# A change to a kernel

A Trainium2 kernel in raw Bass. Each change is traced through the code before it is run; then its result is given, and at the end why.

## The inputs

From the reference program:

~~~python
kernel_name = 'mk_vit_tower_cls_d1_tok_img1024_r4_911b40'
~~~

The reference program's inputs, by name, type and shape:

~~~text
x: float32 [32, 3, 256, 256]
cls_tok: float32 [1, 1, 256]
L0_tok_scharr: float32 [2, 1, 3, 3]
L0_attn_W1: float32 [256, 1024]
L0_attn_b1: float32 [1024]
L0_attn_W2: float32 [256, 256]
L0_attn_b2: float32 [256]
L0_attn_gamma: float32 [256]
L0_attn_beta: float32 [256]
L0_ffn_r1_w: float32 [128, 262]
L0_ffn_r1_b: float32 [128]
L0_ffn_r2_w: float32 [32, 128]
L0_ffn_w_up: float32 [32, 1024, 256]
L0_ffn_w_down: float32 [32, 256, 512]
L0_ffn_a_up: float32 [16, 256, 256]
L0_ffn_a_down: float32 [16, 256, 128]
~~~

## The kernel

This version passes the check below. Parts that the changes do not touch are left out, as marked.

~~~python
from contextlib import ExitStack
import numpy as np
import concourse.bass as bass
from concourse import mybir
P = 128
C3 = 3
D = 256
R = 256
S = R + 1
H = 16
DH = D // H
NE = 32
HID = 128
NST = 8
INTER = 512
# ... lines 16 to 22 stand in the diff
OOB = 1 << 20
CI = 0
CSH = CI + 128
CMK = CSH + 192
CMV = CMK + 256
CBE = CMV + 512
CLE = CBE + 128
CIE = CLE + 128
CSB = CIE + 32
# ... lines 32 to 44 stand in the diff
    c = np.zeros((P, NC_), np.float32)
    p = np.arange(P)
    c[:, CI:CI + 128] = np.eye(128)
    for dy in range(3):
# ... lines 49 to 61 left out
    c[:, CIE:CIE + 32] = np.arange(32) - 64
    c[:, CSB] = e * SLOTS - 1 - OOB
    jn = nb // 4
    for t in range(nb):
        c[t, CTK + t // jn] = 1
        c[t, CTJ + t % jn] = 1
# ... lines 68 to 85 stand in the diff
    f32, f32r, bf16, i32 = mybir.dt.float32, mybir.dt.float32r, mybir.dt.bfloat16, mybir.dt.int32
    ALU, ACT, AX = mybir.AluOpType, mybir.ActivationFunctionType, mybir.AxisListType
    NT = 2 * NB
    NTOK = NB * S
    JN = NB // 4
    CH = JN * S
    ctx = ExitStack()
    with ctx:
        names = set()
        def sb(name, shape, dt=f32):
            return ctx.enter_context(nc.sbuf_tensor(name, shape, dt))
        def sem(name):
            assert name not in names
            names.add(name)
# ... lines 100 to 106 stand in the diff
        ident = cst[:, CI:CI + 128]
        stats8 = sb("stats8", [P, 2, NST])
        n05 = sb("n05", [P, 6])
        r1b_c = sb("r1b_c", [P, 1])
        r2w_sb = sb("r2w_sb", [P, NE])
        slot_token = sb("slot_token", [P, 3 * NE], i32)
        pre_cls = sb("pre_cls", [P, P])
        ph1 = ExitStack()
        def s1(name, shape, dt=f32):
            return ph1.enter_context(nc.sbuf_tensor(name, shape, dt))
# ... lines 117 to 139 left out
        spare = s1("spare", [1, 1])
        sq = s1("sq", [P, 2, 2])
        ps_s = [ctx.enter_context(nc.psum_tensor(f"ps_s{i}", [P, 2, 2, D], f32)) for i in range(2)]
        ps_av = [ctx.enter_context(nc.psum_tensor(f"ps_av{i}", [P, 512], f32)) for i in range(2)]
        ps_f = [ctx.enter_context(nc.psum_tensor(f"ps_f{i}", [P, 512], f32)) for i in range(2)]
        def wait(eng, s, value):
            if isinstance(value, int) and value <= 0:
                return
            eng.wait_ge(s, value)
        def mm3(o, lhs, rhs, first, last):
            lh, ll = lhs
            rh, rl = rhs
            nc.tensor.matmul(o, lh, rh, start=first, stop=False)
            nc.tensor.matmul(o, ll, rh, start=False, stop=False)
            return nc.tensor.matmul(o, lh, rl, start=False, stop=last)
# ... lines 155 to 172 left out
        fill = staging.enter_context(nc.sbuf_tensor("fill", [P, 3, ROW], f32))
        loaded, r1s_loaded, filled = sem("loaded"), sem("r1s_loaded"), sem("filled")
        su_dve, su_act, su_pool, su_pe = sem("su_dve"), sem("su_act"), sem("su_pool"), sem("su_pe")
        with nc.Block() as block:
            loads = [
                (cst[:, :], consts), (w1f, w1.rearrange("(k p) n -> p k n", p=P)), (w2f, w2.rearrange("(k p) n -> p k n", p=P)),
                (r1f, r1w.rearrange("(k p) n -> p k n", p=P)), (tapf, taps), (gbf, gb), (b2f, b2), (clsf, cls_rows),
                (b1uv_sb[:, :], b1uv), (b1qk_sb[:, :], b1qk), (r1b_c[:, :], r1b), (r2w_sb[:, :], r2w),
            ]
            @block.sync
            def _(sp):
# ... lines 184 to 190 stand in the diff
                sp.dma_start(r1st[0:6, :], r1s).then_inc(r1s_loaded, 16)
                sp.wait_ge(r1s_loaded, 16)
            @block.gpsimd
            def _(pool):
# ... lines 195 to 209 left out
            def _(dve):
                tally = [0]
                def link(ins):
                    tally[0] += 1
                    ins.then_inc(su_dve, 1)
                    dve.wait_ge(su_dve, tally[0])
                dve.wait_ge(loaded, 16 * len(loads))
# ... lines 217 to 223 stand in the diff
                link(nc.vector.tensor_scalar(clsn, clsf, mv["z"][:, 0, 0:1], rs["z"][:, 0:1], ALU.subtract, ALU.mult))
                for kt in range(2):
                    nc.vector.tensor_scalar(betaf[:, kt, :], ident, 0.0, gbf[:, 2 + kt:3 + kt], ALU.mult, ALU.add)
                    last = nc.vector.tensor_scalar(w2g[:, kt, :], w2f[:, kt, :], gbf[:, kt:kt + 1], None, ALU.mult)
# ... lines 228 to 296 left out
            def _(act):
# ... lines 298 to 304 left out
                nc.scalar.activation(sccf[0:32, :], ps_av[1][0:32, 0:16], ACT.Silu).then_inc(su_act, 1)
# ... lines 306 to 333 left out
        xf = s1("xf", [P, 2, D])
# ... lines 335 to 337 left out
        x_loaded, gray_a, gray_sum, gray_hi, gray_split = (sem(n) for n in ("x_loaded", "gray_a", "gray_sum", "gray_hi", "gray_split"))
        halo_loaded, conv_done, abs_done, h0_done, h0b_done = (sem(n) for n in ("halo_loaded", "conv_done", "abs_done", "h0_done", "h0b_done"))
        stat_a, ve_a, rs_a, xn_done, xt_ps, xt_hi, xt_done = (sem(n) for n in ("stat_a", "ve_a", "rs_a", "xn_done", "xt_ps", "xt_hi", "xt_done"))
        qk_ps, qk_act, qk_hi, qk_lo, stacked, uv_ps, uv_sum, uv_act = (sem(n) for n in ("qk_ps", "qk_act", "qk_hi", "qk_lo", "stacked", "uv_ps", "uv_sum", "uv_act"))
        cls_ps, cls_act, cls_hi, cls_ready, scores, attn, av_ps, av_out = (sem(n) for n in ("cls_ps", "cls_act", "cls_hi", "cls_ready", "scores", "attn", "av_ps", "av_out"))
        va_done, va_sum, crow_done, crow_out, avt_ps, y_done = (sem(n) for n in ("va_done", "va_sum", "crow_done", "crow_out", "avt_ps", "y_done"))
        stat_z, ve_z, rs_z, z_done, zt_ps, zt_hi, zt_done, w2_ps, h2_done, h2_out = (sem(n) for n in ("stat_z", "ve_z", "rs_z", "z_done", "zt_ps", "zt_hi", "zt_done", "w2_ps", "h2_done", "h2_out"))
        stat_h, ve_h, rs_h, xf_done, xf_out, axf_done = (sem(n) for n in ("stat_h", "ve_h", "rs_h", "xf_done", "xf_out", "axf_done"))
# ... lines 346 to 388 left out
        def _(pe):
# ... lines 390 to 408 left out
            def proj_qk(n, m, kind, unit):
# ... lines 410 to 412 left out
                for a in range(2):
                    col = 512 + 256 * kind + 128 * a
# ... lines 415 to 471 left out
            def body(n, r):
# ... lines 473 to 551 left out
        def _(act):
            def body(n, r):
# ... lines 554 to 594 left out
                if has(gm):
                    act.wait_ge(x_loaded, 32 * (gm + 1))
                    wait(act, gray_split, gm)
                    nc.scalar.activation(g[:, :, :], xb[:, :, 0, :], ACT.Copy,
                                         scale=float(np.float32(GRAY[0]) / 2)).then_inc(gray_a, 1)
# ... lines 600 to 631 left out
        def _(dve):
# ... lines 633 to 651 left out
            def body(n, r):
# ... lines 653 to 748 left out
                if has(d):
                    dve.wait_ge(rs_h, d + 1)
                    wait(dve, xft_ps, d)
                    wait(dve, xf_out, 32 * d)
# ... lines 753 to 758 left out
                    nc.vector.tensor_scalar(sq[:, :, 0:1], mv["x"][:, :, 1:2], float(D) / (D - 1), None, ALU.mult).then_inc(mean_sq, 1)
# ... lines 760 to 763 left out
                if has(c):
                    av_read(2)
                    wait(dve, crow_out, 16 * c)
                    nc.vector.tensor_copy(crow[0:1, :], ps_av[0][0:1, 256:512]).then_inc(crow_done, 1)
# ... lines 768 to 773 left out
                if has(d):
# ... lines 775 to 780 left out
                    nc.vector.tensor_scalar(stats8[:, :, 4:5], sq[:, :, 1:2], float(D) ** 0.5, None, ALU.mult).then_inc(st_done, 1)
            steps(dve, body)
        @block.gpsimd
        def _(pool):
# ... lines 785 to 787 left out
            def body(n, r):
                a, b, c, d, e = n + 2, n + 1, n, n - 1, n - 2
                if has(d):
                    wait(pool, z_done, d)
                    rsqrt("z", ve_z, rs_z, d)
                if has(c):
                    pool.wait_ge(va_done, c + 1)
                    wait(pool, av_ps, av_count(c - 1, 2))
                    nc.gpsimd.tensor_tensor(va2[:, :], va[:, 0, :], va[:, 1, :], ALU.add).then_inc(va_sum, 1)
                if has(b):
                    for kind in range(2):
                        pool.wait_ge(qk_hi, 2 * b + kind + 1)
                        nc.gpsimd.tensor_tensor(qkl[:, 2 * kind:2 * kind + 2, :], qk[:, 2 * kind:2 * kind + 2, :],
                                                qkh[:, 2 * kind:2 * kind + 2, :].bitcast(f32), ALU.subtract).then_inc(qk_lo, 1)
                if has(a):
                    wait(pool, xn_done, a)
                    rsqrt("a", ve_a, rs_a, a)
                    pool.wait_ge(h0_done, a + 1)
                    wait(pool, h2_done, a - 3)
                    nc.gpsimd.tensor_tensor(h0b[(r + 2) % 4][:, :, :], h0[:, :, :],
                                            bias2[:, :].unsqueeze(1).to_broadcast([P, 2, D]), ALU.add).then_inc(h0b_done, 1)
                if has(d):
                    wait(pool, xf_done, d)
                    rsqrt("h", ve_h, rs_h, d)
                    pool.wait_ge(var_sq, d + 1)
                    nc.gpsimd.tensor_tensor(sq[:, :, :], sq[:, :, :], n05[:, 2:6].rearrange("p (a b) -> p a b", a=2),
                                            ALU.pow).then_inc(sq_root, 1)
            steps(pool, body)
        @block.sync
        def _(sp):
# ... lines 818 to 822 left out
            def body(n, r):
                a, b, c, d, e, gm = n + 2, n + 1, n, n - 1, n - 2, n + 3
                if isinstance(n, int) and n == -3:
                    load_x(0)
                nx = n + 4
                if has(nx) and (not isinstance(nx, int) or nx > 0):
                    load_x(nx)
                if has(b):
                    for kind, (dst, slots) in enumerate(((qs, "hhl"), (ks, "hlh"))):
                        sp.wait_ge(qk_hi, 2 * b + kind + 1)
                        sp.wait_ge(qk_lo, 2 * b + kind + 1)
                        for a2 in range(2):
                            for s, part in enumerate(slots):
                                row = 48 * a2 + 16 * s
                                o = dst[(r + 1) % 2]
                                o = o[row:row + 16, :, :] if kind == 0 else o[row:row + 16, a2, :, :]
                                sp.dma_start(o.bitcast(f32), (qkh if part == "h" else qkl)[:, 2 * kind + a2, :].bitcast(f32)).then_inc(stacked, 16)
                if has(gm):
                    wait(sp, conv_done, 2 * gm)
                    sp.wait_ge(gray_split, gm + 1)
                    for out_ap, in_ap in (
                        (halo[1:66, 0:8:2, 1:257], ghl[0:65, :, :]),
                        (halo[0:65, 1:8:2, 1:257], ghl[63:128, :, :]),
                        (halo[65:66, 1:8:4, 1:257], ghl[0:1, 1:4:2, :]),
                        (halo[0:1, 2:8:4, 1:257], ghl[127:128, 0:4:2, :]),
                    ):
                        sp.dma_start(out_ap.bitcast(f32), in_ap.bitcast(f32)).then_inc(halo_loaded, 16)
                if has(d):
                    sp.wait_ge(h2_done, d + 1)
                    for hf in range(2):
# ... lines 853 to 859 stand in the diff
                if has(c):
                    sp.wait_ge(crow_done, c + 1)
                    sp.dma_start(cls_av[bass.ds(c, 1), :], crow[0:1, :]).then_inc(crow_out, 16)
            steps(sp, body)
            sp.wait_ge(h2_out, 32 * NB)
            sp.wait_ge(xf_out, 32 * NB)
# ... lines 866 to 870 left out
            def link(ins, value=None):
                tally[0] += 1
                assert value is None or value == tally[0], (value, tally[0])
                ins.then_inc(s, 1)
                eng.wait_ge(s, tally[0])
            link.tally = tally
            return link
        TI = 2 * JN
        NQ = NT + 1
        hid = [at_all[:, 0:2].rearrange("p i a k q -> p (i a k q)"), at_all[:, 2:4].rearrange("p i a k q -> p (i a k q)"),
               h0b_all[:, :, :, :].rearrange("p i a q -> p (i a q)"), uv_all[:, :, :, :].rearrange("p i a q -> p (i a q)")]
        hid_load = [sem(f"hid_load{c}") for c in range(4)]
        hid_act = sem("hid_act")
        def tiles(k, n):
            return ps_s[k][:, :, :, :].rearrange("p a k q -> p (a k q)")[:, 0:n * NE].rearrange("p (t e) -> p t e", e=NE)
        classes = ExitStack()
        block = classes.enter_context(nc.Block())
# ... lines 888 to 893 stand in the diff
            sp.dma_start(y[B, 0, :], cls_av).then_inc(cls_load, 16)
            sp.dma_start(h0[:, 1, :], cls_rows).then_inc(cls_load, 16)
            for c in range(4):
                sp.dma_start(hid[c][:, 0:TI * P].rearrange("p (m t) -> p m t", t=R),
                             pre_dram[c * JN:(c + 1) * JN].rearrange("m p t -> p m t")).then_inc(hid_load[c], 16)
# ... lines 899 to 905 stand in the diff
            link = chain(dve, ct_dve)
            nc.vector.memset(z[:, 0, :], 0.0)
            nc.vector.memset(xf[:, 0, :], 0.0)
# ... lines 909 to 949 left out
        def _(pool):
            pool.wait_ge(ct_dve, 5)
            nc.gpsimd.tensor_tensor(rs["z"][B, 0:1], ve["z"][B, 0:1], n05[B, 0:1], ALU.pow).then_inc(ct_pool, 1)
            pool.wait_ge(ct_dve, VH_)
            nc.gpsimd.tensor_scalar(ve["h"][B, 0:1], mv["h"][B, 0, 1:2], LN_EPS, None, ALU.add).then_inc(cls_var, 1)
            pool.wait_ge(cls_var, 1)
            nc.gpsimd.tensor_tensor(rs["h"][B, 0:1], ve["h"][B, 0:1], n05[B, 0:1], ALU.pow).then_inc(ct_pool, 1)
            pool.wait_ge(ct_dve, SQ_)
            nc.gpsimd.tensor_tensor(sq[B, 0, :], sq[B, 0, :], n05[B, 2:4], ALU.pow).then_inc(ct_pool, 1)
        @block.scalar
        def _(act):
            def gelu(c):
                act.wait_ge(hid_load[c], 16)
                nc.scalar.activation(hid[c][:, 0:TI * P], hid[c][:, 0:TI * P], ACT.Gelu, bias=r1b_c[:, 0:1]).then_inc(hid_act, 1)
# ... lines 964 to 966 left out
            nc.scalar.activation(axf[B, 0, :], xf[B, 0, :], ACT.Abs).then_inc(ct_act, 1)
# ... lines 968 to 972 left out
        def _(pe):
# ... lines 974 to 993 left out
            nc.tensor.transpose(ps_av[0][0:NST, 0:128], stats8[:, 0, :], ident).then_inc(ct_pe, 1)
# ... lines 995 to 998 left out
            nc.tensor.matmul(ps_f[1][:, 256:384], r1st[:, :], stt[:, 0:128], start=False, stop=True).then_inc(ct_pe, 1)
# ... lines 1000 to 1004 left out
        WAU = 2 * 2 * INTER
        WDN = WAU + 2 * 2 * AINTER
        WCOL = WDN + 5 * D
# ... lines 1008 to 1010 left out
        up_load = [sem("up_load0"), sem("up_load1")]
        down_load = [sem("down_load0"), sem("down_load1")]
        router = ExitStack()
        def s2(name, shape, dt=f32):
            return router.enter_context(nc.sbuf_tensor(name, shape, dt))
        prob = s2("prob", [P, NQ, NE])
        work = s2("work", [P, NQ, NE])
        first = s2("first", [P, NQ, NE])
# ... lines 1019 to 1031 left out
        at_hi = [s2(f"at_hi{k}", [P, NQ, 3 * NE], bf16) for k in range(2)]
        hi_t = [s2(f"hi_t{k}", [P, NQ, 3 * NE], bf16) for k in range(2)]
        by_expert = s2("by_expert", [P, 4 * CH])
        HW = NQ * 3 * NE // 2
        hi_p = [by_expert[:, k * HW:k * HW + HW].bitcast(bf16).rearrange("p (q h) -> p q h", q=NQ) for k in range(2)]
        vacant = s2("vacant", [P, 3 * NE])
        source = s2("source", [P, 3 * NE])
        meta = s2("meta", [P, NQ, ROW - D])
# ... lines 1040 to 1063 left out
        rt_act, rt_pe, rt_dve, rt_pool, sign_done, signs, meta_out = (sem(n) for n in ("rt_act", "rt_pe", "rt_dve", "rt_pool", "sign_done", "signs", "meta_out"))
# ... lines 1065 to 1076 left out
        @block.sync
        def _(sp):
            for m in range(2):
                sp.dma_start(raw[m][:, 0:WDN], wexp[m, :, 0:WDN]).then_inc(up_load[m], 16)
# ... lines 1081 to 1089 stand in the diff
            nc.scalar.activation(prob[:, :, :], work[:, :, :], ACT.Exp).then_inc(rt_act, 1)
            def sign(b):
                act.wait_ge(rt_dve, b * PER + D_SEA)
                nc.scalar.activation(sgn[:, :], score_e[:, SCV:CH], ACT.Sign, bias=cand[:, 0:1].bitcast(f32), scale=-1.0).then_inc(sign_done, 1)
                act.wait_ge(sign_done, b + 1)
                nc.scalar.activation(above[:, SCV:CH], sgn[:, :], ACT.Sign, bias=halves[:, 0:1], scale=-1.0,
                                     accum_out=cnt_act[:, 0:1]).then_inc(signs, 1)
            sign(0)
            with act.Fori(0, (BITS - 1) // BODY) as i:
                for k in range(BODY):
# ... lines 1100 to 1106 stand in the diff
            for i in range(TI):
                last = nc.tensor.transpose(banks[i // 4][:, 128 * (i % 4):128 * (i % 4) + 128],
                                           score_t[:, 4 * i:4 * i + 4, :].rearrange("p c e -> p (c e)"), ident)
            last.then_inc(rt_pe, 1)
            pe.wait_ge(rt_dve, D_SE)
            nc.tensor.matmul(ps_s[0][:, 0, 0, 0:JN], clsk[0:32, :], cst[0:32, CTJ:CTJ + JN], start=True, stop=True).then_inc(rt_pe, 1)
            def total(b):
# ... lines 1114 to 1116 left out
                nc.tensor.matmul(ps_s[1][:, 0, 0, 0:1], cst[:, CBH:CBH + 128], cnt_act[:, 0:1], start=False, stop=True).then_inc(rt_pe, 1)
# ... lines 1118 to 1123 left out
            nc.tensor.matmul(ps_s[1][:, 0, 0, 1:2], cst[:, CLE:CLE + 128], cnt[:, 2:3], start=True, stop=True).then_inc(rt_pe, 1)
            pe.wait_ge(rt_dve, D_SEL)
            nc.tensor.matmul(ps_s[1][:, 0, 0, 2:3], cst[:, CLE:CLE + 128], cnt[:, 3:4], start=True, stop=True).then_inc(rt_pe, 1)
# ... lines 1127 to 1131 left out
            nc.tensor.matmul(ps_av[0][0:NB, 0:NE], clsk[:, 0:NB], cst[:, CBE:CBE + NE], start=True, stop=True).then_inc(rt_pe, 1)
            for k in range(2):
                pe.wait_ge(rt_dve, D_HOT + 2 * k + 2)
                for half, (rhs, ready, count) in enumerate(((hi_p[k], rt_act, 2 + k), (hi_t[k], rt_pool, k + 1))):
                    pe.wait_ge(ready, count)
# ... lines 1137 to 1141 left out
        def _(dve):
# ... lines 1143 to 1156 left out
            dve.wait_ge(rt_act, 1)
# ... lines 1158 to 1167 left out
            link(nc.vector.tensor_tensor(work[:, :, :], score_t[:, :, :], wide(v2), ALU.is_equal))
            link(nc.vector.tensor_tensor(work[:, :, :], work[:, :, :], iota_m, ALU.mult))
            link(nc.vector.tensor_reduce(e1m[:, :], work[:, :, :], AX.X, ALU.min))
            link(nc.vector.tensor_tensor(second[:, :, :], iota_m, wide(e1m), ALU.is_equal))
            link(nc.vector.tensor_tensor(work[:, :, :], first[:, :, :], second[:, :, :], ALU.add))
            nc.vector.tensor_tensor(den[:, :], v1[:, :], v2[:, :], ALU.add)
# ... lines 1174 to 1180 stand in the diff
            link(nc.vector.tensor_tensor(clsk[0:32, :].rearrange("p (c e) -> p c e", c=4),
                                         score_t[0:32, NT, :].unsqueeze(1).to_broadcast([32, 4, NE]),
                                         cst[0:32, CTK:CTK + 4].unsqueeze(2).to_broadcast([32, 4, NE]), ALU.mult), D_SE)
            dve.wait_ge(rt_pe, P_SE)
            se = score_e[:, :].rearrange("p (j s) -> p j s", s=S)
            for b in range((TI + 3) // 4):
# ... lines 1187 to 1251 left out
            link(last, D_HOT)
            for k in range(2):
                link(nc.vector.tensor_tensor(at_hi[k][:, :, :], cst[:, CIO:CIO + 3 * NE].unsqueeze(1).to_broadcast([P, NQ, 3 * NE]),
                                             slot_hi[k][:, :].unsqueeze(2).to_broadcast([P, NQ, 3 * NE]), ALU.is_equal))
# ... lines 1256 to 1263 stand in the diff
        @block.gpsimd
        def _(pool):
            for k in range(2):
                pool.wait_ge(rt_dve, D_HOT + 2 * k + 1)
                nc.gpsimd.tensor_tensor(hi_t[k][:, :, :], at_hi[k][:, :, :],
                                        cst[:, CTN:CTN + NQ].unsqueeze(2).to_broadcast([P, NQ, 3 * NE]), ALU.mult).then_inc(rt_pool, 1)
        block_stack.close()
        router.close()
        CW = CAP + CAP % 2
        slot_tiles = [(s0, min(P, CW - s0)) for s0 in range(0, CW, P)]
        ST = len(slot_tiles)
        experts = ExitStack()
        def s3(name, shape, dt=f32):
            return experts.enter_context(nc.sbuf_tensor(name, shape, dt))
        whi = [s3(f"whi{i}", [P, WCOL], f32r) for i in range(2)]
        wlo = [s3(f"wlo{i}", [P, WCOL], f32r) for i in range(2)]
        xe = [s3(f"xe{i}", [P, ST, ROW]) for i in range(2)]
        xet = [s3(f"xet{i}", [P, 2, 2, CW], f32r) for i in range(2)]
        hs = [s3(f"hs{i}", [P, 2, 5, CW], f32r) for i in range(2)]
        sg = [s3(f"sg{i}", [P, CW]) for i in range(2)]
        hm = [s3(f"hm{i}", [P, CW]) for i in range(2)]
        ye = [s3(f"ye{i}", [P, ST, D]) for i in range(2)]
# ... lines 1286 to 1299 stand in the diff
        dn_piece = [(WDN + 640 * i, WDN + 640 * i + 640) for i in range(DNP)]
        def there(m):
            return not isinstance(m, int) or 0 <= m < NE
        def expert_steps(eng, body):
            for n in range(-1, 4):
                body(n, n % 2)
            with eng.Fori(0, (NE - 8) // 2) as i:
                for k in range(2):
                    body(i * 2 + (4 + k), k)
            for n in range(NE - 4, NE + 1):
                body(n, n % 2)
        block_stack = ExitStack()
        block = block_stack.enter_context(nc.Block())
        def load_count(m, r, per):
            return (m // 2 + 1) * per if isinstance(m, int) else (m + (2 - r)) * (per // 2)
        @block.sync
        def _(sp):
            def load_up(m, r):
                if there(m):
                    wait(sp, w_lo_up, UPP * (m - 1))
                    sp.dma_start(raw[r][:, 0:WDN], wexp[bass.ds(m, 1), :, 0:WDN].rearrange("o p w -> (o p) w")).then_inc(up_load[r], 16)
            def load_down(m, r):
                if there(m):
                    wait(sp, w_lo_dn, DNP * (m - 1))
                    sp.dma_start(raw[r][:, WDN:WCOL], wexp[bass.ds(m, 1), :, WDN:WCOL].rearrange("o p w -> (o p) w")).then_inc(down_load[r], 16)
            def body(n, r):
                if not isinstance(n, int) or n >= 0:
                    load_down(n + 1, 1 - r)
                load_up(n + 3, 1 - r)
            expert_steps(sp, body)
        @block.tensor
        def _(pe):
            def up(n, r, j):
                if j == 0:
                    pe.wait_ge(w_hi_up, UPP * (n + 1))
                    pe.wait_ge(w_lo_up, UPP * (n + 1))
                    pe.wait_ge(xet_done, n + 1)
                b = (5 * r + j) % 2
                wait(pe, h_done, 5 * n + j - 1)
                for part in range(2):
                    for kt in range(2):
                        if j < 4:
                            col = kt * 1024 + part * INTER + j * 128
                        else:
                            col = WAU + kt * 2 * AINTER + part * AINTER
                        last = mm3(ps_s[b][:, part, :, :].rearrange("p k q -> p (k q)")[:, 0:CW],
# ... lines 1346 to 1379 stand in the diff
        def _(act):
            def gate(n, r, j):
                act.wait_ge(up_ps, 5 * n + j + 1)
                wait(act, h_done, 5 * n + j - 1)
                b = (5 * r + j) % 2
                nc.scalar.activation(sg[b][:, :], ps_s[b][:, 0, :, :].rearrange("p k q -> p (k q)")[:, 0:CW], ACT.Silu).then_inc(gate_act, 1)
            def hidden_hi(n, r, j):
                act.wait_ge(h_done, 5 * n + j + 1)
                wait(act, down_ps, ST * (n - 1))
                nc.scalar.activation(hs[r][:, 0, j, :], hm[(5 * r + j) % 2][:, :], ACT.Copy).then_inc(h_hi, 1)
            def split_up(m, r, k):
                if not there(m):
                    return
                if k == 0:
                    act.wait_ge(up_load[r], load_count(m, r, 16))
                    wait(act, up_ps, 5 * (m - 1))
                lo, hi = up_piece[k]
                nc.scalar.activation(whi[r][:, lo:hi], raw[r][:, lo:hi], ACT.Copy).then_inc(w_hi_up, 1)
            def split_down(m, r, k):
                if not there(m):
                    return
                if k == 0:
                    act.wait_ge(down_load[r], load_count(m, r, 16))
                    wait(act, down_ps, ST * (m - 1))
                lo, hi = dn_piece[k]
                nc.scalar.activation(whi[r][:, lo:hi], raw[r][:, lo:hi], ACT.Copy).then_inc(w_hi_dn, 1)
            def weigh(m, r, st):
                if not there(m):
                    return
                if st == 0:
                    act.wait_ge(w_ready, m + 1)
                    wait(act, added, 16 * ST * (m - 1))
                w = slot_tiles[st][1]
# ... lines 1413 to 1448 stand in the diff
            def hidden(n, r, j):
                b = (5 * r + j) % 2
                dve.wait_ge(gate_act, 5 * n + j + 1)
                wait(dve, down_ps, ST * (n - 1))
                o = ps_s[b][:, 1, :, :].rearrange("p k q -> p (k q)")[:, 0:CW]
                wait(dve, h_lo, 5 * n + j - 1)
                if j < 4:
                    nc.vector.tensor_tensor(hm[b][:, :], o, sg[b][:, :], ALU.mult).then_inc(h_done, 1)
                else:
                    nc.vector.scalar_tensor_tensor(hm[b][:, :], o, 0.05, sg[b][:, :], ALU.mult, ALU.mult).then_inc(h_done, 1)
                dve.wait_ge(h_hi, 5 * n + j + 1)
                nc.vector.tensor_tensor(hs[r][:, 1, j, :], hm[b][:, :], hs[r][:, 0, j, :].bitcast(f32), ALU.subtract).then_inc(h_lo, 1)
            def split_lo(piece, done, ready, count, r):
                lo, hi = piece
                dve.wait_ge(ready, count)
                nc.vector.tensor_tensor(wlo[r][:, lo:hi], raw[r][:, lo:hi], whi[r][:, lo:hi].bitcast(f32), ALU.subtract).then_inc(done, 1)
            def row_weight(m, r):
                dve.wait_ge(xe_load[r], load_count(m, r, 16 * ST))
                wait(dve, ye_done, ST * (m - 1))
                mine = cst[:, CIO + m:CIO + m + 1] if isinstance(m, int) else cst[:, bass.ds(m + CIO, 1)]
                nc.vector.scalar_tensor_tensor(is0[r][:, :], xe[r][:, :, D + 2], mine, xe[r][:, :, D], ALU.is_equal, ALU.mult)
# ... lines 1470 to 1539 stand in the diff
        raw_stack.close()
def layouts(x, cls_tok, scharr, W1, b1, W2, b2, gamma, beta, r1_w, r1_b, r2_w, w_up, w_down, a_up, a_down):
    def by_lane(t):
# ... lines 1543 to 1561 left out
def kernel(x, cls_tok, L0_tok_scharr, L0_attn_W1, L0_attn_b1, L0_attn_W2, L0_attn_b2, L0_attn_gamma, L0_attn_beta,
# ... lines 1563 to 1568 left out
    nb = laid["x"].shape[0]
# ... lines 1570 to 1578 left out
~~~

## The check

Each version is built for the chip and then run in the instruction-level simulator with its race detector on. The run must end, and the outputs must be finite and agree with the reference within bounds. A version can fail by a data race, a semaphore race, a deadlock, NaN or inf, wrong values, a read of memory that it has not written, or a refusal by the build. The simulator fills memory that was never written with NaN and refuses most reads of bytes that still belong to an earlier tile.

## Change 1, to the kernel above

~~~diff
--- before.py
+++ after.py
@@ -16,7 +16,7 @@
 AINTER = 128
 NG = 16
 SLOTS = 384
-ROW = 260
+ROW = 259
 LN_EPS = 1e-5
 GRAY = (0.2989, 0.587, 0.114)
 CAP_FACTOR = 1.25
@@ -32,13 +32,11 @@
 CTK = CSB + 1
 CTJ = CTK + 4
 CTM = CTJ + 8
-CTI = CTM + 32
-CFI = CTI + 65
-CEM = CFI + 3
+CEM = CTM + 32
 CIO = CEM + 96
 CTN = CIO + 128
 CP1 = CTN + 65
-CBH = CP1 + 1
+CBH = CP1 + 2
 CRS = CBH + 128
 NC_ = CRS + 1
 def constants(nb):
@@ -68,18 +66,15 @@
         c[(t // jn) * 32:(t // jn) * 32 + 32, CTM + t] = 1
     for t in range(2 * nb):
         q = (t % (2 * jn)) * 4 + t // (2 * jn)
-        c[:, CTI + q] = (t // 2) * S + 1 + (t % 2) * 128 + p
-        c[:, CTN + q] = t
-    c[:nb, CTI + 2 * nb] = np.arange(nb) * S
-    c[:, CTN + 2 * nb] = 2 * nb
-    c[:, CEM:CEM + 96] = ((2 * nb + 1) * P + 1 + p)[:, None] + np.tile(np.arange(3) * P, NE)[None, :]
+        c[:, CTN + q] = t // 2 + 1
+    c[:, CTN + 2 * nb] = p + 1
+    c[:, CEM:CEM + 96] = (nb * S + S + p)[:, None] + np.tile(np.arange(3) * P, NE)[None, :]
     c[:, CIO:CIO + 128] = np.arange(128)
     c[:, CP1] = p + 1
+    c[:, CP1 + 1] = p + 129
     c[:, CBH:CBH + 128] = 0.5 * c[:, CBE:CBE + 128]
     c[:, CRS] = 1
     c[5, CRS] = 1.0 / D
-    for st in range(3):
-        c[:, CFI + st] = nb * S + st * P + p
     return c
 def build(nc, x, cls_rows, w1, b1uv, b1qk, w2, b2, gb, taps, r1w, r1s, r1b, r2w, wexp, consts, out,
           NB=32, CAP=321):
@@ -100,7 +95,7 @@
             return ctx.enter_context(nc.semaphore(name))
         def dram(name, shape, dt=f32):
             return nc.dram_tensor(name, shape, dt, kind="Internal").ap()
-        token_rows = dram("token_rows", [(NT + 1) * P + SLOTS, ROW])
+        token_rows = dram("token_rows", [NTOK + SLOTS, ROW])
         pre_dram = dram("pre_dram", [NB, P, R])
         cls_av = dram("cls_av", [NB, D])
         cst = sb("cst", [P, NC_])
@@ -184,7 +179,7 @@
                 for o, i in loads:
                     sp.dma_start(o, i).then_inc(loaded, 16)
                 sp.wait_ge(su_dve, 3)
-                sp.dma_start(token_rows[(NT + 1) * P:(NT + 1) * P + SLOTS, :].rearrange("(n p) w -> p n w", p=P), fill[:, :, :]).then_inc(filled, 16)
+                sp.dma_start(token_rows[NTOK:NTOK + SLOTS, :].rearrange("(n p) w -> p n w", p=P), fill[:, :, :]).then_inc(filled, 16)
                 sp.dma_start(out[NTOK:NTOK + SLOTS, :].rearrange("(n p) w -> p n w", p=P), fill[:, :, 0:D]).then_inc(filled, 16)
                 sp.wait_ge(filled, 32)
                 sp.wait_ge(su_pool, 1)
@@ -217,7 +212,6 @@
                 nc.vector.memset(fill[:, :, :], 0.0)
                 link(nc.vector.bn_stats(bn["z"][:, 0, :], clsf))
                 link(nc.vector.bn_aggr(mv["z"][:, 0, :], bn["z"][:, 0, :]))
-                nc.vector.tensor_copy(fill[:, :, ROW - 1].bitcast(i32), cst[:, CFI:CFI + 3])
                 link(nc.vector.tensor_scalar(ve["z"][:, 0:1], mv["z"][:, 0, 1:2], LN_EPS, None, ALU.add))
                 link(nc.vector.tensor_copy(w1s[:, 0, :, :], w1f))
                 dve.wait_ge(su_pool, 3)
@@ -853,7 +847,7 @@
                         sp.dma_start(out[bass.ds(d * S + 1 + 128 * hf, 128), :], h2[:, hf, :]).then_inc(h2_out, 16)
                     sp.wait_ge(xf_done, d + 1)
                     for hf in range(2):
-                        sp.dma_start(token_rows[bass.ds(2 * d * P + hf * P, P), 0:D], xf[:, hf, :]).then_inc(xf_out, 16)
+                        sp.dma_start(token_rows[bass.ds(d * S + 1 + 128 * hf, 128), 0:D], xf[:, hf, :]).then_inc(xf_out, 16)
                 if has(e):
                     sp.wait_ge(pre_done, e + 1)
                     sp.dma_start(pre_dram[bass.ds(e, 1), :, :].rearrange("o p t -> (o p) t"), pre[:, :]).then_inc(pre_out, 16)
@@ -888,6 +882,7 @@
         cls_load, ct_dve, ct_pe, ct_pool, ct_act, cls_var, cls_out = (sem(n) for n in ("cls_load", "ct_dve", "ct_pe", "ct_pool", "ct_act", "cls_var", "cls_out"))
         B = slice(0, NB)
         clsr = h0[:, 0, :]
+        by_image = token_rows[0:NTOK, :].rearrange("(b s) w -> b s w", s=S)
         Z_, ZT_, VH_, XF_, SQ_, ST_, XT_, PRE_ = 6, 8, 11, 12, 16, 19, 21, 22
         @block.sync
         def _(sp):
@@ -899,7 +894,7 @@
             sp.wait_ge(ct_dve, VH_)
             sp.dma_start(out[0:NTOK, :].rearrange("(b s) w -> b s w", s=S)[:, 0, :], h2[B, 0, :]).then_inc(cls_out, 16)
             sp.wait_ge(ct_dve, XF_)
-            sp.dma_start(token_rows[NT * P:NT * P + P, 0:D], xf[:, 0, :]).then_inc(cls_out, 16)
+            sp.dma_start(by_image[:, 0, 0:D], xf[B, 0, :]).then_inc(cls_out, 16)
             sp.wait_ge(cls_out, 32)
         @block.vector
         def _(dve):
@@ -1081,9 +1076,11 @@
             sp.dma_start(raw[0][:, WDN:WCOL], wexp[0, :, WDN:WCOL]).then_inc(down_load[0], 16)
             sp.wait_ge(rt_dve, D_SCO)
             for c in range(4):
-                sp.dma_start(token_rows[c * TI * P:(c + 1) * TI * P, D:ROW].rearrange("(i p) w -> p i w", p=P), meta[:, c:NT:4, :]).then_inc(meta_out, 16)
-            sp.dma_start(token_rows[NT * P:NQ * P, D:ROW], meta[:, NT, :]).then_inc(meta_out, 16)
-            sp.wait_ge(meta_out, 80)
+                for hf in range(2):
+                    sp.dma_start(by_image[c * JN:(c + 1) * JN, 1 + 128 * hf:129 + 128 * hf, D:ROW].rearrange("b p w -> p b w"),
+                                 meta[:, 4 * hf + c:NT:8, :]).then_inc(meta_out, 16)
+            sp.dma_start(by_image[:, 0, D:ROW], meta[B, NT, :]).then_inc(meta_out, 16)
+            sp.wait_ge(meta_out, 144)
         @block.scalar
         def _(act):
             act.wait_ge(rt_dve, D_LOG)
@@ -1100,7 +1097,10 @@
                     sign(i * BODY + (1 + k))
             for k in range(2):
                 act.wait_ge(rt_dve, D_HOT + 2 * k + 1)
-                nc.scalar.activation(hi_p[k][:, :, :], at_hi[k][:, :, :], ACT.Copy, scale=cst[:, CP1:CP1 + 1]).then_inc(rt_act, 1)
+                for hf in range(2):
+                    halves_of = [t[:, 0:NT, :].rearrange("p (j f c) h -> p f j (c h)", f=2, c=4)[:, hf] for t in (hi_p[k], at_hi[k])]
+                    nc.scalar.activation(halves_of[0], halves_of[1], ACT.Copy, scale=cst[:, CP1 + hf:CP1 + hf + 1])
+                nc.scalar.activation(hi_p[k][:, NT, :], at_hi[k][:, NT, :], ACT.Copy, scale=0.0).then_inc(rt_act, 1)
         @block.tensor
         def _(pe):
             pe.wait_ge(rt_dve, D_SCO)
@@ -1174,7 +1174,6 @@
             link(nc.vector.tensor_tensor(prob[:, :, :], prob[:, :, :], work[:, :, :], ALU.mult))
             nc.vector.reciprocal(top[:, :], den[:, :])
             link(nc.vector.scalar_tensor_tensor(flat(score_t), flat(work), -1.0, flat(prob), ALU.add, ALU.add))
-            nc.vector.tensor_copy(meta[:, :, 3].bitcast(i32), cst[:, CTI:CTI + NQ])
             nc.vector.tensor_tensor(meta[:, :, 0], v1[:, :], top[:, :], ALU.mult)
             nc.vector.tensor_tensor(meta[:, :, 1], v2[:, :], top[:, :], ALU.mult)
             link(nc.vector.tensor_scalar(meta[:, :, 2], e0m[:, :], 64.0, None, ALU.add), D_SCO)
@@ -1256,8 +1255,8 @@
                 link(nc.vector.tensor_tensor(at_lo[k][:, :, :], cst[:, CIO:CIO + P].unsqueeze(1).to_broadcast([P, NQ, P]),
                                              slot_lo[k][:, :].unsqueeze(2).to_broadcast([P, NQ, P]), ALU.is_equal))
             dve.wait_ge(rt_pe, P_INV)
-            nc.vector.tensor_scalar(vacant[:, :], ps_f[0][:, 0:3 * NE], 0.0, None, ALU.is_equal)
-            link(nc.vector.tensor_scalar(source[:, :], ps_f[1][:, 0:3 * NE], float(P), -1.0, ALU.mult, ALU.add))
+            nc.vector.tensor_scalar(vacant[:, :], ps_f[1][:, 0:3 * NE], 0.0, None, ALU.is_equal)
+            link(nc.vector.tensor_scalar(source[:, :], ps_f[1][:, 0:3 * NE], float(S), -float(S), ALU.mult, ALU.add))
             nc.vector.tensor_tensor(vacant[:, :], vacant[:, :], cst[:, CEM:CEM + 3 * NE], ALU.mult)
             link(nc.vector.tensor_tensor(source[:, :], source[:, :], ps_f[0][:, 0:3 * NE], ALU.add))
             link(nc.vector.tensor_tensor(slot_token[:, :], source[:, :], vacant[:, :], ALU.add))
@@ -1286,14 +1285,10 @@
         weight = [s3(f"weight{i}", [P, ST]) for i in range(2)]
         is0 = [s3(f"is0{i}", [P, ST]) for i in range(2)]
         wd = [s3(f"wd{i}", [P, ST]) for i in range(2)]
-        which = [s3(f"which{i}", [P, ST], i32) for i in range(2)]
-        tok = [s3(f"tok{i}", [P, ST], i32) for i in range(2)]
-        spare = s3("spare_pool", [1, 1])
         xe_load = [sem("xe_load0"), sem("xe_load1")]
         w_hi_up, w_hi_dn, w_lo_up, w_lo_dn, xet_ps, xet_hi, xet_done = (sem(n) for n in ("w_hi_up", "w_hi_dn", "w_lo_up", "w_lo_dn", "xet_ps", "xet_hi", "xet_done"))
         up_ps, gate_act, h_done, h_hi, h_lo, down_ps, ye_done = (sem(n) for n in ("up_ps", "gate_act", "h_done", "h_hi", "h_lo", "down_ps", "ye_done"))
-        w_part, w_ready, tok_ready, added = (sem(n) for n in ("w_part", "w_ready", "tok_ready", "added"))
-        carried, which_ready = sem("carried"), sem("which_ready")
+        w_part, w_ready, added = (sem(n) for n in ("w_part", "w_ready", "added"))
         UPP, DNP = 4, 2
         WPC = WDN // UPP
         up_piece = [(WPC * i, WPC * i + WPC) for i in range(UPP)]
@@ -1346,34 +1341,43 @@
                                    (whi[r][:, col:col + 128], wlo[r][:, col:col + 128]),
                                    (xet[r][:, 0, kt, :], xet[r][:, 1, kt, :]), kt == 0, kt == 1)
                 last.then_inc(up_ps, 1)
-            def down(m, r):
-                pe.wait_ge(h_hi, 5 * m + 5)
-                pe.wait_ge(h_lo, 5 * m + 5)
-                pe.wait_ge(w_hi_dn, DNP * (m + 1))
-                pe.wait_ge(w_lo_dn, DNP * (m + 1))
-                for st, (s0, w) in enumerate(slot_tiles):
-                    wait(pe, ye_done, ST * m + st - 1)
-                    for j in range(5):
-                        col = WDN + j * D
-                        last = mm3(ps_av[(ST * r + st) % 2][0:w, 0:D], (hs[r][:, 0, j, s0:s0 + w], hs[r][:, 1, j, s0:s0 + w]),
-                                   (whi[r][:, col:col + D], wlo[r][:, col:col + D]), j == 0, j == 4)
-                    last.then_inc(down_ps, 1)
+            def down(m, r, st):
+                if not there(m):
+                    return
+                if st == 0:
+                    pe.wait_ge(h_hi, 5 * m + 5)
+                    pe.wait_ge(h_lo, 5 * m + 5)
+                    pe.wait_ge(w_hi_dn, DNP * (m + 1))
+                    pe.wait_ge(w_lo_dn, DNP * (m + 1))
+                s0, w = slot_tiles[st]
+                wait(pe, ye_done, ST * m + st - 1)
+                for j in range(5):
+                    col = WDN + j * D
+                    last = mm3(ps_av[(ST * r + st) % 2][0:w, 0:D], (hs[r][:, 0, j, s0:s0 + w], hs[r][:, 1, j, s0:s0 + w]),
+                               (whi[r][:, col:col + D], wlo[r][:, col:col + D]), j == 0, j == 4)
+                last.then_inc(down_ps, 1)
+            def turn(m, r):
+                if not there(m):
+                    return
+                pe.wait_ge(xe_load[r], load_count(m, r, 16 * ST))
+                wait(pe, xet_done, m)
+                for kt in range(2):
+                    for st, (s0, w) in enumerate(slot_tiles):
+                        last = nc.tensor.transpose(ps_f[kt][:, s0:s0 + w], xe[r][0:w, st, kt * 128:kt * 128 + 128], ident[0:w, 0:w])
+                last.then_inc(xet_ps, 1)
             def body(n, r):
                 if there(n):
                     up(n, r, 0)
                     up(n, r, 1)
-                if there(n + 1):
-                    pe.wait_ge(xe_load[1 - r], load_count(n + 1, 1 - r, 16 * ST))
-                    wait(pe, xet_done, n + 1)
-                    for kt in range(2):
-                        for st, (s0, w) in enumerate(slot_tiles):
-                            last = nc.tensor.transpose(ps_f[kt][:, s0:s0 + w], xe[1 - r][0:w, st, kt * 128:kt * 128 + 128], ident[0:w, 0:w])
-                    last.then_inc(xet_ps, 1)
-                if there(n - 1):
-                    down(n - 1, 1 - r)
+                down(n - 1, 1 - r, 0)
                 if there(n):
                     up(n, r, 2)
+                down(n - 1, 1 - r, 1)
+                turn(n + 1, 1 - r)
+                if there(n):
                     up(n, r, 3)
+                down(n - 1, 1 - r, 2)
+                if there(n):
                     up(n, r, 4)
             expert_steps(pe, body)
         @block.scalar
@@ -1413,36 +1417,39 @@
                 act.wait_ge(down_ps, ST * m + st + 1)
                 nc.scalar.activation(ye[r][0:w, st, :], ps_av[(ST * r + st) % 2][0:w, 0:D], ACT.Copy,
                                      scale=weight[r][0:w, st:st + 1]).then_inc(ye_done, 1)
-            def rows_of(m, r):
-                first = 3 * m if isinstance(m, int) else bass.ds(3 * m, ST)
-                places = slot_token[:, first:first + ST] if isinstance(m, int) else slot_token[:, first]
-                nc.scalar.activation(which[r][:, :], places, ACT.Copy).then_inc(which_ready, 1)
+            def turned_hi(m, r):
+                if not there(m):
+                    return
+                act.wait_ge(xet_ps, m + 1)
+                wait(act, up_ps, 5 * (m - 1))
+                for kt in range(2):
+                    last = nc.scalar.activation(xet[r][:, 0, kt, :], ps_f[kt][:, 0:CW], ACT.Copy)
+                last.then_inc(xet_hi, 1)
             def body(n, r):
-                if isinstance(n, int) and n == -1:
-                    rows_of(0, 0)
-                    rows_of(1, 1)
                 if there(n):
-                    for j in range(2):
-                        gate(n, r, j)
-                        hidden_hi(n, r, j)
+                    gate(n, r, 0)
+                    hidden_hi(n, r, 0)
+                    gate(n, r, 1)
+                    hidden_hi(n, r, 1)
+                split_down(n, r, 0)
+                split_down(n, r, 1)
+                weigh(n - 1, 1 - r, 0)
+                if there(n):
+                    gate(n, r, 2)
+                    hidden_hi(n, r, 2)
                 split_up(n + 1, 1 - r, 0)
+                weigh(n - 1, 1 - r, 1)
+                turned_hi(n + 1, 1 - r)
                 split_up(n + 1, 1 - r, 1)
-                weigh(n - 1, 1 - r, 0)
+                if there(n):
+                    gate(n, r, 3)
+                    hidden_hi(n, r, 3)
+                weigh(n - 1, 1 - r, 2)
                 split_up(n + 1, 1 - r, 2)
                 split_up(n + 1, 1 - r, 3)
-                weigh(n - 1, 1 - r, 1)
-                split_down(n, r, 0)
-                weigh(n - 1, 1 - r, 2)
-                split_down(n, r, 1)
                 if there(n):
-                    for j in range(2, 5):
-                        gate(n, r, j)
-                        hidden_hi(n, r, j)
-                    wait(act, added, 16 * ST * (n - 1))
-                    act.wait_ge(xe_load[r], load_count(n, r, 16 * ST))
-                    nc.scalar.activation(tok[r][:, :], xe[r][:, :, D + 3].bitcast(i32), ACT.Copy).then_inc(tok_ready, 1)
-                if there(n + 2) and (not isinstance(n, int) or n >= 0):
-                    rows_of(n + 2, r)
+                    gate(n, r, 4)
+                    hidden_hi(n, r, 4)
             expert_steps(act, body)
         @block.vector
         def _(dve):
@@ -1470,70 +1477,60 @@
                 nc.vector.scalar_tensor_tensor(wd[r][:, :], xe[r][:, :, D + 2], mine, xe[r][:, :, D + 1], ALU.not_equal, ALU.mult).then_inc(w_part, 1)
                 dve.wait_ge(w_part, m + 1)
                 nc.vector.tensor_tensor(weight[r][:, :], is0[r][:, :], wd[r][:, :], ALU.add).then_inc(w_ready, 1)
+            def turned_lo(m, r):
+                if not there(m):
+                    return
+                dve.wait_ge(xet_hi, m + 1)
+                for kt in range(2):
+                    last = nc.vector.tensor_tensor(xet[r][:, 1, kt, :], ps_f[kt][:, 0:CW], xet[r][:, 0, kt, :].bitcast(f32), ALU.subtract)
+                last.then_inc(xet_done, 1)
+            def up_lo(m, r, k):
+                if there(m):
+                    split_lo(up_piece[k], w_lo_up, w_hi_up, UPP * m + k + 1, r)
             def body(n, r):
                 if there(n):
                     hidden(n, r, 0)
                     hidden(n, r, 1)
-                if there(n + 1):
-                    dve.wait_ge(xet_ps, n + 2)
-                    for kt in range(2):
-                        last = nc.vector.tensor_copy(xet[1 - r][:, 0, kt, :], ps_f[kt][:, 0:CW])
-                    last.then_inc(xet_hi, 1)
-                    dve.wait_ge(xet_hi, n + 2)
-                    for kt in range(2):
-                        last = nc.vector.tensor_tensor(xet[1 - r][:, 1, kt, :], ps_f[kt][:, 0:CW], xet[1 - r][:, 0, kt, :].bitcast(f32), ALU.subtract)
-                    last.then_inc(xet_done, 1)
-                    for k in range(UPP):
-                        split_lo(up_piece[k], w_lo_up, w_hi_up, UPP * (n + 1) + k + 1, 1 - r)
-                if there(n):
                     for k in range(DNP):
                         split_lo(dn_piece[k], w_lo_dn, w_hi_dn, DNP * n + k + 1, r)
+                    hidden(n, r, 2)
+                up_lo(n + 1, 1 - r, 0)
+                turned_lo(n + 1, 1 - r)
+                up_lo(n + 1, 1 - r, 1)
+                if there(n):
+                    hidden(n, r, 3)
                 if there(n + 1):
                     row_weight(n + 1, 1 - r)
+                up_lo(n + 1, 1 - r, 2)
+                up_lo(n + 1, 1 - r, 3)
                 if there(n):
-                    hidden(n, r, 2)
-                    hidden(n, r, 3)
                     hidden(n, r, 4)
             expert_steps(dve, body)
         @block.gpsimd
         def _(pool):
             last_row = pool.to_reg(NTOK + SLOTS - 1)
-            last_token = pool.to_reg(NQ * P + SLOTS - 1)
-            def carry(count):
-                wait(pool, carried, count)
-                nc.gpsimd.tensor_tensor(spare[:, :], ident[0:1, 0:1], ident[0:1, 0:1], ALU.add).then_inc(carried, 1)
-            def adds_before(n):
-                return max(0, n) if isinstance(n, int) else n
-            def gathers_before(n):
-                return min(NE, n + 2) if isinstance(n, int) else n + 2
-            def gather(m, r):
-                pool.wait_ge(which_ready, m + 1)
+            def gather(m):
+                if not there(m):
+                    return
+                r = m % 2
                 wait(pool, xet_ps, m - 1)
                 wait(pool, w_ready, m - 1)
-                wait(pool, tok_ready, m - 1)
-                carry(m if isinstance(m, int) and m < 2 else m + ST * adds_before(m - 2))
-                for st in range(ST):
+                for st, (s0, w) in enumerate(slot_tiles):
                     nc.gpsimd.indirect_dma_start(
-                        out=xe[r][:, st, :], out_offset=None, in_=token_rows,
-                        in_offset=bass.IndirectOffsetOnAxis(ap=which[r][:, st:st + 1], axis=0),
-                        bounds_check=last_token, oob_is_err=True).then_inc(xe_load[r], 16)
-            def body(n, r):
-                if isinstance(n, int) and n == -1:
-                    gather(0, 0)
-                    gather(1, 1)
-                if there(n - 1):
-                    pool.wait_ge(tok_ready, n)
-                    wait(pool, added, 16 * ST * (n - 1))
-                    for st, (s0, w) in enumerate(slot_tiles):
-                        pool.wait_ge(ye_done, ST * (n - 1) + st + 1)
-                        carry(ST * (n - 1) + st + gathers_before(n))
-                        nc.gpsimd.indirect_dma_start(
-                            out=out, out_offset=bass.IndirectOffsetOnAxis(ap=tok[1 - r][0:w, st:st + 1], axis=0),
-                            in_=ye[1 - r][0:w, st, :], in_offset=None, bounds_check=last_row, oob_is_err=True,
-                            compute_op=ALU.add).then_inc(added, 16)
-                if there(n + 2) and (not isinstance(n, int) or n >= 0):
-                    gather(n + 2, r)
-            expert_steps(pool, body)
+                        out=xe[r][0:w, st, :], out_offset=None, in_=token_rows,
+                        in_offset=bass.IndirectOffsetOnAxis(ap=slot_token[0:w, 3 * m + st:3 * m + st + 1], axis=0),
+                        bounds_check=last_row, oob_is_err=True).then_inc(xe_load[r], 16)
+            gather(0)
+            gather(1)
+            for m in range(NE):
+                gather(m + 2)
+                wait(pool, added, 16 * ST * m)
+                for st, (s0, w) in enumerate(slot_tiles):
+                    pool.wait_ge(ye_done, ST * m + st + 1)
+                    nc.gpsimd.indirect_dma_start(
+                        out=out, out_offset=bass.IndirectOffsetOnAxis(ap=slot_token[0:w, 3 * m + st:3 * m + st + 1], axis=0),
+                        in_=ye[m % 2][0:w, st, :], in_offset=None, bounds_check=last_row, oob_is_err=True,
+                        compute_op=ALU.add).then_inc(added, 16)
             pool.wait_ge(added, 16 * ST * NE)
         block_stack.close()
         experts.close()
~~~

### Trace

1. Hunks in order.
- `ROW` goes from 260 to 259; `CTI` and `CFI` go, and `CP1` gets two columns.
- `CTN` now holds image+1; `CEM` gets base `nb*S+S+p`.
- `token_rows` is indexed like `out`, with `NTOK+SLOTS` rows; the fill, `xf`, class and `meta` stores move, and `meta_out` goes from 80 to 144.
- The DVE copies into `fill[:, :, ROW-1]` and `meta[:, :, 3]` go.
- `hi_p` is written by three activations, with one `rt_act` increment.
- `vacant` reads `ps_f[1]`; `source` scales by `S`.
- `which`, `tok`, `spare_pool`, `tok_ready`, `carried` and `which_ready` go.
- The PE, ACT and DVE expert bodies are reordered; the `xet` high copy moves to ACT (`turned_hi`).
- Pool is unrolled, indexes with `slot_token`, and gathers only `xe[r][0:w, st, :]`.

2. Indices, with NB=32, S=257, NTOK=8224, NT=64, JN=8, TI=16. Tile t has `q = (t % 16)*4 + t//16`. With t%16 = 2j+hf this is q = 8j+4hf+c, which matches `meta[:, 4*hf+c:NT:8]` (8 tiles, images 8c+j) and the pattern `(j f c)`. `source` = (image+1)*257 − 257 + `ps_f[0]`. For hf=0 the row is image*257+p+1, and for hf=1 it is image*257+p+129, as in the `xf` store at `d*S+1+128*hf`. A class token has `CTN` = p+1 and `hi_p` = 0, giving row p*257. A vacant slot gives −257 + 8224 + 257 + p + 128*st, inside 8224..8607 = `last_row`. Which of `hi_p` and `hi_t` feeds `ps_f[0]` is set in lines 1137 to 1141, left out; the removed `source` line, `ps_f[1]*P − 1 + ps_f[0]`, fits `hi_p` in `ps_f[0]`. The bf16 one-hots hold integers up to 256 (p+129) and 128, all exact. `meta_out` counts 4*2+1 = 9 DMAs, 144.

3. Removed setup copy. The copy into `fill` carried no increment, so `su_dve` counts stay. `memset(fill)` comes before the link that makes `su_dve` 1, and the store waits for 3. Rows 0..8223 are written by the `xf`, class and `meta` stores in all 259 columns; rows 8224..8607 by the fill. No gathered row is unwritten.

4. The `hi_p` activations. The first two write tiles 0..63 in disjoint halves, and the third writes tile 64 and carries the increment. ACT's queue is strict FIFO by the Trainium skill's "TensorE: Matmul & The Clock Gate", and PE waits for `rt_act >= 2+k` as before. The views are four-dimensional bf16 SBUF, each starting at a multiple of two bytes. `scale=0.0` multiplies a finite one-hot and yields 0.

5. Partial gather. CAP=321 gives CW=322, `slot_tiles` = (0,128), (128,128), (256,66), ST=3. The removed gather wrote `out=xe[r][:, st, :]`, all 128 partitions for every st. The new one writes `out=xe[r][0:w, st, :]`, so for st=2 only partitions 0..65. Who writes `xe[r][66:128, 2, :]`? `xe` is allocated by `s3` after `router.close()`, and the gather is its only writer in the expert blocks, which are printed. The readers:
- `turn` reads `xe[r][0:w, st, ...]`, inside the written part.
- `row_weight` is unchanged and reads `xe[r][:, :, D + 2]`, `xe[r][:, :, D]` and `xe[r][:, :, D + 1]` over all 128 partitions and all three tiles.

So `scalar_tensor_tensor(is0[r][:, :], xe[r][:, :, D + 2], mine, xe[r][:, :, D], ...)` reads partitions 66..127 of tile 2, bytes never written under the name `xe0`.

6. When is that read reached? DVE's `body(-1, 1)` skips the `there(n)` parts and runs `up_lo(0,0,0)`, `turned_lo(0,0)`, `up_lo(0,0,1)`, then `row_weight(0, 0)`.
- ACT `body(-1)`: `split_up(0,0,0)` waits for `up_load[0] >= 16`, issued in the router block. `turned_hi(0,0)` waits for `xet_ps >= 1`.
- PE `turn(0,0)` waits for `xe_load[0] >= load_count(0,0,48)` = 48, met by the three DMAs of `gather(0)`, whose waits (−1) are skipped.
- DVE then sees `w_hi_up` 1, `xet_hi` 1 and `w_hi_up` 2.

All waits are met, so the read occurs on trip −1 on every schedule. The bytes lie in SBUF freed by `ph1` or `router`, or never used; the placement cannot be formed, since tile shapes are left out. If they belong to an earlier tile, the simulator refuses the read. If they were never written, that too is a fault by the check, a read of memory that it has not written; `weigh` uses only `weight[r][0:w, st:st+1]`, so what is read there does not reach `out`. Both cases are reads of memory this tile has not written.

7. PSUM `ps_f` across three engines. ACT reads after `xet_ps >= m+1`, DVE after `xet_hi >= m+1`, and PE's next `turn(m)` waits for `xet_done >= m`. The three accesses to each bank form a chain. `turned_hi(m)` overwrites `xet[r]` after `up_ps >= 5*(m-1)`, all ups of expert m−2; DVE's low half follows through `xet_hi`.

8. Deadlock, trip n=0.
- PE `up(0,0,0)` needs `w_lo_up >= 4` and `xet_done >= 1`, both from trip −1.
- `up(0,0,2)` needs `h_done >= 1`.
- `turn(1,1)` needs `xe_load[1] >= 48` and `xet_done >= 1`.
- ACT reaches `turned_hi(1)` after `gate(0,0,2)`, which PE feeds before `turn`.

On a middle trip n=10, `turn(11)` needs `gather(11)`. Pool issues it at m=9, after the scatters of expert 8, waiting for `xet_ps >= 10` and `w_ready >= 10`, made on trip 8. The scatters of 8 need `ye_done >= 27` from `weigh(8,·,2)` on trip 9. `weigh(9,·,0)` waits for `added >= 48*8`, the scatters through expert 7. `down(9,·,2)` waits for `ye_done >= 28`, from `weigh(9,·,0)`, early in ACT's trip 10. Each wait points backwards. On the last trip, n=32, only `down(31)` and `weigh(31)` run, and `added` ends at 48*32.

9. Removed `carry` and `tok_ready` waits. `gather(m)` still waits for `xet_ps >= m-1` and `w_ready >= m-1`, which cover both remaining readers of `xe[r]`. Scatter-adds of expert m wait for `added >= 48*m`, the full count of earlier ones; within one expert the rows are distinct, vacant rows included. The offsets now come from `slot_token`, written by DVE in the router block, which `block_stack.close()` ends before the expert block opens. ACT's wait on `added` at 48*(m−1) falls on whole-expert totals, since Pool issues the next expert's scatters only after that total.

10. Ranking. The indices, counts and bank chains close on printed lines. The read in `row_weight(0, 0)` of `xe0[66:128, 2, 256:259]` has no writer and happens on every schedule at the first expert trip. A stop could come earlier only in the router lines left out. The run is expected to fail there on a read of unwritten or earlier-tile bytes. A NaN report is the lesser possibility, and a pass requires the simulator to let that read through, because the values go unused.

Verdict before the run: it reads memory that it has not written, or goes out of bounds (chance of passing: 14 in 100).

### Result

The version read memory that it had not written, or went out of bounds.

~~~text
RuntimeError: Attempt to read data for sbuf tensor xe0 (id: 131) accessed memory that's potentially conflicting with
  - at_lo1 (line 1010, 
~~~

## Trying a fix

Steps 5, 6 and 10 found it: `xe0` is the tile of the `row_weight(0, 0)` read, partitions 66 to 127 of tile 2. The cut message adds the earlier owner `at_lo1`, whose line is 1010. Narrowing the three `row_weight` operations keeps the partial gather.

~~~diff
--- before.py
+++ after.py
@@ -1473,9 +1473,14 @@
                 dve.wait_ge(xe_load[r], load_count(m, r, 16 * ST))
                 wait(dve, ye_done, ST * (m - 1))
-                mine = cst[:, CIO + m:CIO + m + 1] if isinstance(m, int) else cst[:, bass.ds(m + CIO, 1)]
-                nc.vector.scalar_tensor_tensor(is0[r][:, :], xe[r][:, :, D + 2], mine, xe[r][:, :, D], ALU.is_equal, ALU.mult)
-                nc.vector.scalar_tensor_tensor(wd[r][:, :], xe[r][:, :, D + 2], mine, xe[r][:, :, D + 1], ALU.not_equal, ALU.mult).then_inc(w_part, 1)
+                parts = ((P, 0, ST - 1), (slot_tiles[-1][1], ST - 1, ST))
+                for w, lo, hi in parts:
+                    mine = cst[0:w, CIO + m:CIO + m + 1] if isinstance(m, int) else cst[0:w, bass.ds(m + CIO, 1)]
+                    nc.vector.scalar_tensor_tensor(is0[r][0:w, lo:hi], xe[r][0:w, lo:hi, D + 2], mine, xe[r][0:w, lo:hi, D], ALU.is_equal, ALU.mult)
+                    last = nc.vector.scalar_tensor_tensor(wd[r][0:w, lo:hi], xe[r][0:w, lo:hi, D + 2], mine, xe[r][0:w, lo:hi, D + 1], ALU.not_equal, ALU.mult)
+                last.then_inc(w_part, 1)
                 dve.wait_ge(w_part, m + 1)
-                nc.vector.tensor_tensor(weight[r][:, :], is0[r][:, :], wd[r][:, :], ALU.add).then_inc(w_ready, 1)
+                for w, lo, hi in parts:
+                    last = nc.vector.tensor_tensor(weight[r][0:w, lo:hi], is0[r][0:w, lo:hi], wd[r][0:w, lo:hi], ALU.add)
+                last.then_inc(w_ready, 1)
             def turned_lo(m, r):
                 if not there(m):
~~~

The first two tiles are gathered on 128 partitions and the last on 66, so every operand of `row_weight` now lies in gathered bytes, and `weigh` reads only weights so written. `w_part` and `w_ready` still rise once per expert, on the last operation of each group. The main risk is a second fault hidden behind the first trip, in the unrolled Pool stream without `carry` or in the reordered bodies, whose printed waits appear to close. Chance of passing: 77 in 100.

The patched version passed the check.

The pass confirms the narrowed reads, and shows no second fault in the reordered bodies or the Pool stream; it was not run on a chip. The patch cures the fault: the read is gone, no wait is added and the partial gather stays. It gives up `row_weight`'s three whole-tile operations for six. The forecast's "every operand of `row_weight` now lies in gathered bytes" holds only for the `xe` operands; `cst`, `is0` and `wd` are not gathered.

## Why change 1 failed

Most reads of bytes that still belong to an earlier tile are refused, here although the values are not used; the rule comes from the check and its message. Before the change the full gather `out=xe[r][:, st, :]` wrote every partition that `row_weight` read.

By the code, only the checker objects: stale bytes enter `is0`, `wd` and `weight` on partitions 66 to 127 of column 2, VectorE lanes have no cross-partition path by the Trainium skill's "VectorE: DVE Perf Modes", and `weigh` and the scatter take only `0:w` (not run on a chip).

The trace in hindsight. Step 5 decided it by setting the `0:w` gather against the 128-partition reads; step 6 placed the read on trip −1. One detail of step 4 is false: the `hi_p` and `at_hi` views are three-dimensional once `[:, hf]` is taken, not four-dimensional; this did not bear on the result. Step 2 rested on left-out lines for which of `hi_p` and `hi_t` feeds `ps_f[0]`, so step 10 is wrong to say that the indices close on printed lines. Step 6 could not form the placement of `xe`. The message settles the placement in an earlier tile's bytes, and the read was refused. The patched version keeps the indices, `meta_out` at 144 and the reordered expert bodies, so the check accepted those, and the earlier stop in the router lines did not occur. The trace named no second fault, and none showed.

To carry over. When a gather or load is narrowed to `0:w` partitions of a ragged last tile, list every reader of that buffer and check that each reads only those partitions or that another instruction writes the tail first.
